# A change to a kernel

A Trainium2 kernel in raw Bass. Each change is traced through the code before it is run; then its result is given, and at the end why.

## The inputs

From the reference program:

~~~python
kernel_name = 'mk_seq_preln_d2_jaxref_r4_506c82'
~~~

The reference program's inputs, by name, type and shape:

~~~text
L0_attn_x: float32 [1, 4096, 256]
L0_attn_ln1_w: float32 [4, 256]
L0_attn_ln1_b: float32 [4, 256]
L0_attn_attn_w: float32 [4, 256, 768]
L0_attn_attn_b: float32 [4, 768]
L0_attn_aproj_w: float32 [4, 256, 256]
L0_attn_aproj_b: float32 [4, 256]
L0_attn_ln2_w: float32 [4, 256]
L0_attn_ln2_b: float32 [4, 256]
L0_attn_fc_w: float32 [4, 256, 1024]
L0_attn_fc_b: float32 [4, 1024]
L0_attn_mproj_w: float32 [4, 1024, 256]
L0_attn_mproj_b: float32 [4, 256]
L0_ffn_router_w: float32 [256, 8]
L0_ffn_router_b: float32 [8]
L0_ffn_expert_w: float32 [8, 256, 256]
L0_ffn_expert_b: float32 [8, 256]
L1_attn_u_w: float32 [512, 256]
L1_attn_u_b: float32 [512]
L1_attn_v_w: float32 [512, 256]
L1_attn_v_b: float32 [512]
L1_attn_o_w: float32 [256, 512]
L1_attn_o_b: float32 [256]
L1_attn_t_zero: float32 [8, 1]
L1_attn_t_pos: float32 [8, 511]
L1_ffn_Wr: float32 [256, 8]
L1_ffn_br: float32 [8]
L1_ffn_ln_g: float32 [256]
L1_ffn_ln_b: float32 [256]
L1_ffn_W1: float32 [8, 256, 1024]
L1_ffn_b1: float32 [8, 1024]
L1_ffn_W2: float32 [8, 1024, 256]
L1_ffn_b2: float32 [8, 256]
~~~

## The kernel

This version passes the check below. Parts that the changes do not touch are left out, as marked.

~~~python
from contextlib import ExitStack
import concourse.bass as bass
from concourse import mybir
F32 = mybir.dt.float32
ALU = mybir.AluOpType
ACT = mybir.ActivationFunctionType
AX_X = mybir.AxisListType.X
P = 128
S = 4096
E = 256
EH = E // P
L = 4
H = 16
HD = E // H
QW = 3 * HD
CT = 4
CW = CT * P
NC = S // CW
NT = S // P
NG = L * NC
F = 4 * E
FC = F // P
NX = 8
D1 = 512
MC = D1 // P
XW = 2 * EH * F
# ... lines 27 to 32 stand in the diff
TURN = 0.15915494309189535
ROUND = 12582912.0
TWO_PI = 6.2831845
def shape_constants():
    import numpy as np
    h = np.arange(H)
    base = np.zeros((H, H))
    for k in range(H // 2 + 1):
        g = np.sqrt(1 / H) if k in (0, H // 2) else np.sqrt(2 / H)
        base[:, k] = g * np.cos(2 * np.pi * h * k / H)
        if 0 < k < H // 2:
            base[:, H // 2 + k] = g * np.sin(2 * np.pi * h * k / H)
    one = np.float32
    k = np.fft.fftfreq(H).astype(one)[[*range(H // 2 + 1), *range(1, H // 2)]]
    ks = np.fft.fftfreq(S).astype(one)[:, None, None]
    km = np.sqrt(ks ** 2 + k[None, :, None] ** 2 + k[None, None, :] ** 2 + one(1e-10))
    filt = np.cos(np.arctan(np.log(km + one(1e-10)).astype(np.float64))).reshape(S, E)
    lam = np.arange(S, dtype=one) / one(S)
    t = np.arange(S, dtype=one) * one(0.1)
# ... lines 52 to 54 left out
    return {
        "c_heads": np.kron(base, base).astype(one),
        "c_filter": np.ascontiguousarray(scale.reshape(P, EH, S)).astype(one),
        "c_low": np.triu(np.ones((P, P)), 1).astype(one),
        "c_slot": np.arange(SLOTS).astype(one),
        "c_token": np.arange(S).reshape(NC, P, CT).transpose(1, 0, 2).reshape(P, NT).astype(one),
        "c_fill": np.tile(np.array([0] * (2 * E + 1) + [S] + [0] * (PAY - 2 * E - 2)), (P, 1)).astype(one),
# ... lines 62 to 64 left out
def attention(nc, d, x, ident, bank, order, filled):
    with ExitStack() as ctx:
        def sb(name, *shape):
            return ctx.enter_context(nc.sbuf_tensor(name, [P, *shape], F32))
        filt = sb("filt", 2, EH, CW)
# ... lines 70 to 73 left out
        mp_w = sb("mp_w", FC, E)
# ... lines 75 to 77 left out
        fc_b = sb("fc_b", FC)
# ... lines 79 to 81 left out
        xt1 = sb("xt1", EH, CW)
        xt2 = sb("xt2", EH, CW)
# ... lines 84 to 86 left out
        whole = sb("whole", 2, 2, H, QW)
# ... lines 88 to 92 left out
        ham_t = sb("ham_t", EH, CW)
        coef = sb("coef", EH, CW)
        hid = sb("hid", FC, CW)
# ... lines 96 to 105 left out
        names = """x_in0 x_rest ident_in heads_in ap_in filt_in0 filt_in1 at_w_in ln1_in at_s_in fc_w_in mp_w_in mp_s_in
            before_in back_pe back_act t1_pe t1_act qkv_pe qkv_act added biased pool_step prep cosd
            ham_step ham_done third_step third_done turn_step whole_done tp_pe tp_act r_pe filt_dve g_pe res1 var1 rs1_pool ln1_done var2 rs2_pool
            ln2_done t2_pe t2_act fc_pe gelu mm_pe res2 pb_done mb_done eps held_pool held_sp zeroed""".split()
        s = {n: ctx.enter_context(nc.semaphore(n)) for n in names}
# ... lines 111 to 137 left out
        block = ctx.enter_context(nc.Block())
        @block.sync
        def _(sp):
            def by_channel(to, name, l, done):
                sp.dma_start(to, d[name][l].rearrange("(k p) -> p k", p=P),
                             allow_slow_non_contiguous=True).then_inc(s[done], 16)
            def matrix(to, name, l, done):
                sp.dma_start(to, d[name][l].rearrange("(k p) n -> p k n", p=P)).then_inc(s[done], 16)
# ... lines 146 to 165 left out
            def load_before(g, parity, start):
# ... lines 167 to 170 left out
                first = qkv[0:1, 0, 1:HW1, :] if start else qkv[P - 1:P, CT * (1 - parity) + CT - 1, 1:HW1, :]
                sp.dma_start(dif[0:1, 0, 0, :, :], first).then_inc(s["before_in"], 16)
            def load_filter(g, c, parity):
                hold(sp, s["filt_dve"], g - 1)
                sp.dma_start(filt[:, parity, :, :], d["c_filter"][:, :, bass.ds(CW * c, CW)]).then_inc(s[f"filt_in{parity}"], 16)
# ... lines 176 to 178 left out
            def layer(l, last):
                for c in range(NC):
                    if c == 3 and not (isinstance(l, int) and l == 0):
                        hold(sp, s["fc_pe"], FC * NC * l)
                        hold(sp, s["gelu"], FC * NC * l)
# ... lines 184 to 194 left out
            for l in range(L):
                sp.dma_start(hid[:, 2 * l:2 * l + 2, 0:E],
# ... lines 197 to 207 left out
        def _(pe):
            def turn(rows_of, done):
                for e in range(EH):
                    for t in range(CT):
                        mm = pe.transpose(bank[e][:, t * P:(t + 1) * P], rows_of[:, t, e * P:(e + 1) * P], ident[:, :])
                mm.then_inc(s[done], 1)
            def compose_back():
                pe.wait_ge(s["heads_in"], 16)
                pe.wait_ge(s["ap_in"], 16 * L)
                for l in range(L):
                    for e in range(EH):
                        for k in range(EH):
                            mm = pe.matmul(bank[2 + l][:, e * E:(e + 1) * E], heads[:, k, e * P:(e + 1) * P],
                                           hid[:, 2 * l + k, 0:E], start=(k == 0), stop=(k == EH - 1))
                mm.then_inc(s["back_pe"], 1)
            def step(n, parity):
# ... lines 224 to 227 left out
                if on(n):
# ... lines 229 to 231 left out
                    for t in range(CT):
                        for j in range(2):
                            if t:
                                after(pe, s["qkv_act"], 8 * n + (2 * t + j - 1))
                            for k in range(EH):
                                mm = pe.matmul(bank[6 + j][:, 0:W2], xt1[:, k, t * P:(t + 1) * P],
                                               at_w[:, k, W2 * j:W2 * j + W2], start=(k == 0), stop=(k == EH - 1))
                            mm.then_inc(s["qkv_pe"], 1)
# ... lines 240 to 243 left out
                if on(n - 2):
# ... lines 245 to 249 left out
                    for e in range(EH):
                        for k in range(EH):
                            mm = pe.matmul(bank[6 + e][:, :], heads[:, k, e * P:(e + 1) * P], ham_t[:, k, :],
                                           start=(k == 0), stop=(k == EH - 1))
                    mm.then_inc(s["r_pe"], 1)
                if on(n - 3):
# ... lines 256 to 258 left out
                    for f in range(FC):
                        if f > 1:
                            after(pe, s["gelu"], FC * (n - 3) + (f - 1))
                        for k in range(EH):
                            mm = pe.matmul(bank[2 + f % 2][:, :], fc_w[:, k, f * P:(f + 1) * P], xt2[:, k, :],
                                           start=(k == 0), stop=(k == EH - 1))
                        mm.then_inc(s["fc_pe"], 1)
# ... lines 266 to 274 left out
                if on(n - 3):
                    after(pe, s["gelu"], FC * (n - 2))
                if on(n - 2):
                    after(pe, s["filt_dve"], n - 1)
                    for b in range(2):
                        for t in range(2):
                            at = (2 * b + t) * P
                            for k in range(EH):
                                mm = pe.matmul(bank[2 + b][:, t * E:(t + 1) * E], coef[:, k, at:at + P],
                                               back_w[:, bass.ds((n - 2) // NC, 1), k, :].rearrange("p l e -> p (l e)"),
                                               start=(k == 0), stop=(k == EH - 1))
                    mm.then_inc(s["g_pe"], 1)
                if on(n - 3):
                    after(pe, s["mp_w_in"], 16 * ((n - 3) // NC + 1))
                    after(pe, s["res2"], n - 3)
                    for b in range(2):
                        for t in range(2):
                            at = (2 * b + t) * P
                            for f in range(FC):
                                mm = pe.matmul(bank[4 + b][:, t * E:(t + 1) * E], hid[:, f, at:at + P],
                                               mp_w[:, f, :], start=(f == 0), stop=(f == FC - 1))
                        mm.then_inc(s["mm_pe"], 1)
# ... lines 297 to 299 left out
        def _(act):
            def turned(ln, to, done):
                for e in range(EH):
                    ins = nc.scalar.activation(to[:, e, :], bank[e][:, :], ACT.Identity,
                                               bias=ln[:, 1, e:e + 1], scale=ln[:, 0, e:e + 1])
                ins.then_inc(s[done], 1)
            def whole_turns(g, b, parity):
                i = 2 * g + b
                a = CT * parity + 2 * b
                to = turns1[:, :, :, :] if b else cosv[:, 0, :, :, :]
# ... lines 310 to 315 left out
                nc.scalar.activation(to, qkv[:, a:a + 2, 1:HW1, :], ACT.Identity, scale=TURN,
                                     bias=quarter[:, 0:1]).then_inc(k, 1)
                act.wait_ge(k, 2 * i + 1)
                nc.scalar.activation(whole[:, b, :, :, :], to, ACT.Identity,
                                     bias=up_to_whole[:, 0:1]).then_inc(k, 1)
                act.wait_ge(k, 2 * i + 2)
                nc.scalar.activation(whole[:, b, :, :, :], whole[:, b, :, :, :], ACT.Identity,
# ... lines 323 to 327 left out
            def step(n, parity):
                if on(n - 2):
                    after(act, s["tp_pe"], n - 1)
                    for e in range(EH):
                        ins = nc.scalar.activation(ham_t[:, e, :], bank[e][:, :], ACT.Copy)
                    ins.then_inc(s["tp_act"], 1)
                if on(n):
                    after(act, s["ham_done"], 2 * (n - 1))
                    for t in range(CT):
                        for j in range(2):
                            after(act, s["qkv_pe"], 8 * n + (2 * t + j + 1))
                            to = qkv[:, CT * parity + t, 1 + 8 * j:9 + 8 * j, :]
                            nc.scalar.activation(to.rearrange("p h w -> p (h w)"), bank[6 + j][:, 0:W2],
                                                 ACT.Copy).then_inc(s["qkv_act"], 1)
# ... lines 342 to 351 left out
                if on(n - 3):
                    for f in range(FC):
                        after(act, s["fc_pe"], FC * (n - 3) + (f + 1))
                        if f == 0:
                            after(act, s["mm_pe"], 2 * (n - 3))
                        nc.scalar.activation(hid[:, f, :], bank[2 + f % 2][:, :], ACT.Gelu,
# ... lines 358 to 366 left out
                if isinstance(n, int) and n == 1:
                    act.wait_ge(s["back_pe"], 1)
                    for l in range(L):
                        ins = nc.scalar.activation(back_w[:, l, :, :].rearrange("p k n -> p (k n)"),
                                                   bank[2 + l][:, :], ACT.Copy)
# ... lines 372 to 375 left out
        def _(pool):
            def minus(o, a, b):
                return nc.gpsimd.tensor_tensor(o, a, b, ALU.subtract)
# ... lines 379 to 382 left out
            def prep(i, b, parity):
# ... lines 384 to 393 left out
                minus(cosv[:, b, :, :, :], turns, whole[:, b, :, :, :]).then_inc(s["prep"], 1)
            def third_part(g, b, parity):
                i = 2 * g + b
                B, C = quaternions(b, parity)[1:]
                to, other = third[:, b, :, :, :], term[:, :, :, :]
# ... lines 399 to 403 left out
                nc.gpsimd.tensor_tensor(to, B[0], C[3], ALU.mult).then_inc(k, 1)
                for j, (p, q, f) in enumerate(((B[2], C[1], ALU.add), (B[3], C[0], ALU.subtract), (None, None, ALU.add))):
                    hold(pool, k, 5 * i + (2 * j + 1))
                    ins = nc.gpsimd.tensor_tensor(to, to, other, f)
# ... lines 408 to 419 left out
            def step(n, parity):
# ... lines 421 to 434 left out
                if on(n):
                    hold(pool, s["at_s_in"], 32 * (n // NC + 1))
                    for t in range(CT):
# ... lines 438 to 440 left out
                        plus(rows_of, rows_of, at_b[:, :]).then_inc(s["added"], 1)
                        hold(pool, s["added"], CT * n + (t + 1))
# ... lines 443 to 460 left out
            for to, v in ((half, -0.5), (quarter, 0.25), (up_to_whole, ROUND), (down_again, -ROUND)):
                nc.gpsimd.memset(to[:, :], v).then_inc(s["zeroed"], 1)
# ... lines 463 to 465 left out
        def _(dve):
# ... lines 467 to 476 left out
            def norm(g, to, mv, rs, done=None):
                for t in range(CT):
                    ins = nc.vector.tensor_scalar(to(t), tile(g, t), mv[:, t, 0:1], rs[:, t:t + 1],
                                                  ALU.subtract, ALU.mult)
# ... lines 481 to 488 left out
            def hamilton(g, b, parity):
# ... lines 490 to 493 left out
                to = ham[:, 2 * b:2 * b + 2, :].rearrange("p t (h d) -> p t h d", h=H)
                t0 = hb[0][:, :, :, :]
                u, v, z, acc, w = [hb[j][:, :, :, :] for j in range(1, 6)]
                mul, add, sub = ALU.mult, ALU.add, ALU.subtract
# ... lines 498 to 517 left out
                op(to, A[0], acc, mul)
# ... lines 519 to 528 left out
                op(to, to, acc, sub, 19)
                op(v, v, u, add, 20)
                op(to, to, z, sub, 22)
                op(v, A[2], v, mul, 23)
                dve.wait_ge(s["ham_step"], base + 26)
                nc.vector.tensor_tensor(to, to, v, sub).then_inc(s["ham_done"], 1)
# ... lines 535 to 557 left out
                        ins = nc.vector.tensor_tensor(
                            coef[:, e, :], bank[6 + e][:, :],
                            filt[:, parity, e, :], ALU.mult)
                    ins.then_inc(s["filt_dve"], 1)
                if on(n + 1):
                    after(dve, s["rs1_pool"], 2 * (n + 2) if first_norm else n + 2 + NC)
                    after(dve, s["t1_pe"], n + 1)
                    after(dve, s["t2_pe"], n - 2)
                    norm(n + 1, lambda t: xn[:, t, :], mv1, rs1, "ln1_done")
                if on(n - 1):
                    hamilton(n - 1, 1, 1 - parity)
                if on(n - 2):
                    after(dve, s["pb_done"], n - 1)
                    after(dve, s["g_pe"], n - 1)
                    add_banks(n - 2, 2, "res1", lambda b: None)
                    stats(n - 2, mv2, "var2")
            steps(dve, step)
def tail(nc, d, out, x, ident, bank, order, filled):
# ... lines 576 to 588 stand in the diff
        w1 = arena[:, 0:NX * XW].rearrange("p (x w) -> p x w", x=NX)[:, :, 0:EH * F].rearrange("p x (k f) -> p x k f", k=EH)
        w2 = arena[:, 0:NX * XW].rearrange("p (x w) -> p x w", x=NX)[:, :, EH * F:].rearrange("p x (f n) -> p x f n", f=FC)
        eb = sb("eb", CT, E)
        ub = sb("ub", MC)
        vb = sb("vb", MC)
        tz = sb("tz", MC)
        ob = sb("ob", E)
        rw = sb("rw", 2, EH, NX)
        rb = sb("rb", 2, NX)
# ... lines 598 to 606 stand in the diff
        ve = sb("ve2", NT)
        sc = [sb(f"sc{i}", NT) for i in range(5)]
        half = sb("half2", 3, NT)
        lg = sb("lg", NT, NX)
        ex = sb("ex", NT, NX)
        pick = sb("pick", NT, NX)
        mg = sb("mg", NT, NX)
        mx = sb("mx", NT)
        gate = sb("gate", NT)
        low = sb("low", P)
        ones = sb("ones", P)
        count = sb("count", NX)
        tiles = sb("tiles", NX)
        ends = [sb("ends0", NX), sb("ends1", NX)]
        owner = sb("owner", SLOTS)
        slot_no = sb("slot_no", SLOTS)
        token = sb("token", NT)
        dest = sb("dest", NT)
        dest_i = ctx.enter_context(nc.sbuf_tensor("dest_i", [P, NT], I32))
# ... lines 626 to 632 stand in the diff
            xs_pe xs_act hr_pe hr_dve ht_pe ht_act y_pe y_dve out0 out1 held3""".split()
        s = {n: ctx.enter_context(nc.semaphore("f_" + n)) for n in names}
# ... lines 635 to 641 stand in the diff
        xn_t = hid[:, 4, 0:EH * P].rearrange("p (k n) -> p k n", k=EH)
        y_b = hid[:, 5, 0:E]
        ge = hid[:, 6, 0:SLOTS * NX].rearrange("p (n x) -> p n x", x=NX)
        b2 = rt[:, :, :, :].rearrange("p a k n -> p (a k n)").rearrange("p (x e) -> p x e", x=NX)
        in_n = [rows[:, 0, b, :] for b in range(2)]
        in_r = [rows[:, b, 2:4, :].rearrange("p t e -> p (t e)")[:, 0:PAY - E] for b in range(2)]
        res = [rows[:, 1, b, :] for b in range(2)]
        tok = [toki[:, b:b + 1] for b in range(2)]
        xc = x[:, :, :].rearrange("p (c t) e -> p c t e", t=CT)
        def after(eng, what, value):
            if not isinstance(value, int) or value > 0:
                eng.wait_ge(what, value)
        def slots(eng, step):
            for n in range(-1, 4):
                step(n, n % 2, n // 2)
            with eng.Fori(2, SLOTS // 2 - 1) as pair:
                for b in range(2):
                    step(2 * pair + b, b, pair)
            for n in range(SLOTS - 2, SLOTS + 1):
                step(n, n % 2, n // 2)
        block = ctx.enter_context(nc.Block())
        def load(eng, e, done):
            eng.dma_start(w1[:, e, :, :], d["L1_ffn_W1"][e].rearrange("(k p) f -> p k f", p=P)).then_inc(s[done], 16)
            eng.dma_start(w2[:, e, :, :], d["L1_ffn_W2"][e].rearrange("(k p) f -> p k f", p=P)).then_inc(s[done], 16)
        @block.sync
        def _(sp):
            for c in range(NC):
                sp.dma_start(x0[:, c], x_in[:, c]).then_inc(s[f"x0_in{c}"], 16)
            for i, (w, b) in enumerate((("L0_ffn_router_w", "L0_ffn_router_b"), ("L1_ffn_Wr", "L1_ffn_br"))):
                sp.dma_start(rw[:, i, :, :], d[w].rearrange("(k p) n -> p k n", p=P)).then_inc(s["rw_in"], 16)
# ... lines 672 to 682 stand in the diff
            heads = d["L1_attn_t_zero"].rearrange("(m h) o -> h (m o)", h=2)
            for h in range(2):
                sp.dma_start(tz[64 * h:64 * h + 64, :], heads[h].partition_broadcast(64), allow_slow_non_contiguous=True).then_inc(s["at_in"], 16)
            sp.dma_start(ob[:, :], d["L1_attn_o_b"].partition_broadcast(P)).then_inc(s["at_in"], 16)
            for i, name in enumerate(("L1_ffn_ln_g", "L1_ffn_ln_b")):
                sp.dma_start(lng[:, i, :], d[name].rearrange("(k p) -> p k", p=P), allow_slow_non_contiguous=True).then_inc(s["e2_in"], 16)
            sp.dma_start(b1[:, :, :], d["L1_ffn_b1"].rearrange("x (f p) -> p x f", p=P), allow_slow_non_contiguous=True).then_inc(s["e2_in"], 16)
            sp.dma_start(low[:, :], d["c_low"]).then_inc(s["const_in"], 16)
            sp.dma_start(slot_no[:, :], d["c_slot"].partition_broadcast(P)).then_inc(s["const_in"], 16)
            sp.dma_start(token[:, :], d["c_token"]).then_inc(s["const_in"], 16)
            sp.wait_ge(s["ex_pe"], NT)
            for e in range(NX // 2):
                if e == 2:
                    sp.wait_ge(s["o_pe"], NC)
                    sp.wait_ge(s["logits"], 2 * NC)
                load(sp, e, "w_in")
                sp.wait_ge(s["w_in"], 32 * (e + 1))
            sp.dma_start(b2, d["L1_ffn_b2"].rearrange("x e -> (x e)").partition_broadcast(P)).then_inc(s["b2_in"], 16)
            def fetch(n, b, first):
                if not first:
# ... lines 703 to 705 left out
                if not first:
                    sp.wait_ge(s["y_dve"], n - 1)
                    sp.sem_inc(s["held3"], 1)
                sp.dma_start(in_r[b], order[bass.ds(P * n, P), E:PAY]).then_inc(s[f"r_in{b}"], 16)
# ... lines 710 to 716 left out
        def _(pe):
            def turn(kind, c, of):
                pe.wait_ge(s["rows_" + kind], c + 1)
                before = {"a": [("a", c)], "b": [("a", NC), ("b", c), ("c", c - 3)],
                          "c": [("b", min(c + 4, NC)), ("c", c)]}[kind]
                for other, count in before:
                    after(pe, s["evac_" + other], count)
                for e in range(EH):
                    for t in range(CT):
                        mm = pe.transpose(bank[e][:, t * P:(t + 1) * P], of(t)[:, e * P:(e + 1) * P], ident[:, :])
                mm.then_inc(s["turned_" + kind], 1)
            def route(i, c, of):
                pe.wait_ge(s["evac_" + "ac"[i]], c + 1)
                for t in range(CT):
                    for k in range(EH):
                        mm = pe.matmul(bank[2 if i == 0 else 5][:, NX * (CT * c + t):NX * (CT * c + t + 1)],
                                       of[:, k, t * P:(t + 1) * P], rw[:, i, k, :], start=(k == 0), stop=(k == EH - 1))
                mm.then_inc(s["logits"], 1)
            def biases():
                pe.wait_ge(s["picked"], 1)
                for c in range(NC):
                    mm = pe.transpose(bank[c // 4][0:NX * CT, P * (c % 4):P * (c % 4 + 1)],
                                      mg[:, CT * c:CT * c + CT, :].rearrange("p t x -> p (t x)"), ident[:, :])
                mm.then_inc(s["mgt_pe"], 1)
                pe.wait_ge(s["mgt_act"], 1)
                for c in range(NC):
                    if c > 2:
                        pe.wait_ge(s["bias_dve"], c - 2)
                    for t in range(CT):
                        mm = pe.matmul(bank[2 + 2 * (c % 3) + t // 2][:, (t % 2) * E:(t % 2 + 1) * E],
                                       mgt[0:NX * CT, P * c:P * c + P], eb[0:NX * CT, t, :], start=True, stop=True)
                    mm.then_inc(s["bias_pe"], 1)
            pe.wait_ge(s["rw_in"], 16 * 5)
# ... lines 750 to 771 stand in the diff
                if c:
                    pe.wait_ge(s["o_dve"], c)
                for t in range(CT):
                    for m in range(MC):
                        mm = pe.matmul(bank[6 + t // 2][:, (t % 2) * E:(t % 2 + 1) * E], su[:, m, t * P:(t + 1) * P],
                                       ow[:, m, :], start=(m == 0), stop=(m == MC - 1))
                mm.then_inc(s["o_pe"], 1)
            def route_c(c):
                turn("c", c, lambda t: pay[:, CT * c + t, 0:E])
                route(1, c, rt_c)
            for c in range(NC):
# ... lines 783 to 798 stand in the diff
            route_c(NC - 3)
            project(NC - 1)
            route_c(NC - 2)
            route_c(NC - 1)
            pe.wait_ge(s["picked"], 2)
            pe.wait_ge(s["const_in"], 48)
            pe.wait_ge(s["u_act"], 8 * NC)
            pe.wait_ge(s["o_dve"], NC)
            picked = pick[:, :, :].rearrange("p t x -> p (t x)")
            pe.matmul(bank[4][:, 0:NT * NX], low[:, :], picked, start=True, stop=True)
            pe.matmul(bank[3][:, 0:NT * NX], ones[:, :], picked, start=True, stop=True).then_inc(s["ranks_pe"], 1)
            def expert(n):
                return pe.value_load(owner_i[0:1, bass.ds(n, 1)], min_val=0, max_val=NX - 1)
            def step(n, b, pair):
                up = not isinstance(n, int) or 0 <= n < SLOTS
                down = not isinstance(n, int) or n > 0
                if up:
                    e = expert(n)
                if down:
                    e_down = expert(n - 1)
                if up:
# ... lines 820 to 822 left out
                    for q in range(2):
                        for k in range(EH):
                            mm = pe.matmul(bank[1 + q][:, :], xn_t[:, k, :],
                                           w1[:, bass.ds(e, 1), k, 512 * q:512 * q + 512].rearrange("p x f -> p (x f)"),
                                           start=(k == 0), stop=(k == EH - 1))
                    mm.then_inc(s["hr_pe"], 1)
                if not isinstance(n, int) or n + 1 < SLOTS:
                    after(pe, s[f"n_in{1 - b}"], 16 * (pair + (b + 1)))
                    after(pe, s["xs_act"], n + 1)
                    for k in range(EH):
                        mm = pe.transpose(bank[0][:, k * P:(k + 1) * P], in_n[1 - b][:, k * P:(k + 1) * P], ident[:, :])
                    mm.then_inc(s["xs_pe"], 1)
                if down:
                    after(pe, s["ht_act"], n)
                    after(pe, s["y_dve"], n - 1)
                    for f in range(FC):
                        mm = pe.matmul(bank[5][:, 0:E], h_t[:, f, :], w2[:, bass.ds(e_down, 1), f, :].rearrange("p x n -> p (x n)"),
                                       start=(f == 0), stop=(f == FC - 1))
                    mm.then_inc(s["y_pe"], 1)
                if up:
                    after(pe, s["hr_dve"], n + 1)
                    after(pe, s["ht_act"], n)
                    for f in range(FC):
                        mm = pe.transpose(bank[3 + f // 4][:, (f % 4) * P:(f % 4 + 1) * P], h_rows[:, f * P:(f + 1) * P], ident[:, :])
                    mm.then_inc(s["ht_pe"], 1)
            pe.wait_ge(s["owners"], 1)
# ... lines 849 to 880 stand in the diff
                    act.wait_ge(s["u_pe"], 8 * c + q + 1)
                    to, b = ((su, ub), (sv, vb))[q % 2]
                    nc.scalar.activation(to[:, q // 2, :], bank[2 + (8 * c + q) % 3][:, :], ACT.Silu,
                                         bias=b[:, q // 2:q // 2 + 1]).then_inc(s["u_act"], 1)
                if c > 2:
                    evac_c(c - 3)
            for c in range(NC - 3, NC):
                evac_c(c)
            act.wait_ge(s["e2_in"], 48)
            softmax(1)
            def step(n, b, pair):
                if not isinstance(n, int) or n + 1 < SLOTS:
                    after(act, s["xs_pe"], n + 2)
                    after(act, s["hr_pe"], n + 1)
                    for k in range(EH):
                        ins = nc.scalar.activation(xn_t[:, k, :], bank[0][:, k * P:(k + 1) * P], ACT.Identity,
                                                   bias=lng[:, 1, k:k + 1], scale=lng[:, 0, k:k + 1])
                    ins.then_inc(s["xs_act"], 1)
                if not isinstance(n, int) or 0 <= n < SLOTS:
# ... lines 900 to 902 left out
                    for f in range(FC):
# ... lines 904 to 910 left out
        def _(pool):
# ... lines 912 to 923 left out
            for i, v in enumerate((-0.5, 0.5, -1.0)):
# ... lines 925 to 927 left out
            def add_in(c):
                pool.wait_ge(s[f"x0_in{c}"], 16)
                nc.gpsimd.tensor_tensor(xc[:, c], xc[:, c], x0[:, c], ALU.add).then_inc(s["added"], 1)
            def small(kind, c):
                now = slice(CT * c, CT * c + CT)
# ... lines 933 to 935 left out
                pool.wait_ge(s["moments_" + kind], c + 1)
                plus(v, var, EPS)
                if kind == "a":
                    last = nc.gpsimd.tensor_tensor(rstd, v, half[:, 0, now], ALU.pow)
                elif kind == "b":
# ... lines 941 to 946 left out
                    plus(a, rstd, 1.0)
                    times(b, rstd, mean)
                    last = nc.gpsimd.tensor_scalar(b, b, -1.0, 1.0, ALU.mult, ALU.mult)
                else:
                    power(rstd, v, half[:, 0, now])
                    times(v, rstd, rstd)
                    times(v, v, var)
                    plus(v, v, EPS)
                    power(t, v, half[:, 0, now])
                    times(t, t, rstd)
                    last = nc.gpsimd.tensor_tensor(ir, v, half[:, 1, now], ALU.pow)
                last.then_inc(s["small_" + kind], 1)
            def add_ob(c):
                pool.wait_ge(s["ahead"], c + 1)
                nc.gpsimd.tensor_tensor(xc[:, c], xc[:, c], ob[:, :].unsqueeze(1).broadcast_to([P, CT, E]),
                                        ALU.add).then_inc(s["ob_done"], 1)
            add_in(0)
            for c in range(NC):
# ... lines 965 to 970 stand in the diff
            add_ob(0)
            for c in range(NC):
                if c + 1 < NC:
                    add_ob(c + 1)
                small("c", c)
            pool.wait_ge(filled, 16 * SLOTS)
            pool.wait_ge(s["dest_done"], 1)
            for i in range(NT):
                nc.gpsimd.indirect_dma_start(order, bass.IndirectOffsetOnAxis(dest_i[:, i:i + 1], 0), pay[:, i, :], None,
                                             bounds_check=SLOTS * P - 1, oob_is_err=False).then_inc(s["sent"], 16)
            pool.wait_ge(s["sent"], 16 * NT)
            pool.wait_ge(s["w_in"], 32 * (NX // 2))
            for e in range(NX // 2, NX):
                load(pool, e, "w_late")
                pool.wait_ge(s["w_late"], 32 * (e - NX // 2 + 1))
                pool.sem_inc(s["w_in"], 32)
            def step(n, b, pair):
                if isinstance(n, int) and not 0 < n <= SLOTS:
# ... lines 989 to 992 left out
                nc.gpsimd.indirect_dma_start(out_rows, bass.IndirectOffsetOnAxis(tok[1 - b], 0), res[1 - b], None,
                                             bounds_check=S - 1, oob_is_err=False).then_inc(s[f"out{1 - b}"], 16)
# ... lines 995 to 998 left out
        def _(dve):
# ... lines 1000 to 1008 left out
            def norm(kind, c, scale):
                dve.wait_ge(s["small_" + kind], c + 1)
                if kind == "a":
                    after(dve, s["turned_a"], c - 1)
                else:
                    dve.wait_ge(s["turned_a"], NC)
                    after(dve, s["turned_b"], c - 1)
                for t in range(CT):
                    i = CT * c + t
                    ins = V.tensor_scalar(rows[:, c % 2, t, :], x[:, i, :], mv[:, i, 0:1], scale[:, i:i + 1],
                                          ALU.subtract, ALU.mult)
                ins.then_inc(s["rows_" + kind], 1)
            def choose(i):
# ... lines 1022 to 1033 left out
                V.tensor_tensor(lg[:, :, :], lg[:, :, :], mx[:, :].unsqueeze(2).broadcast_to([P, NT, NX]), ALU.subtract).then_inc(s["expd"], 1)
# ... lines 1035 to 1041 left out
                V.tensor_tensor(pick[:, :, :], pick[:, :, :], mx[:, :].unsqueeze(2).broadcast_to([P, NT, NX]), ALU.is_equal)
                dve.wait_ge(s["expd"], 2 * i + 2)
                V.tensor_reduce(gate[:, :], ex[:, :, :], AX_X, ALU.add)
                dve.drain()
                V.reciprocal(gate[:, :], gate[:, :])
                dve.drain()
                V.tensor_tensor(mg[:, :, :], pick[:, :, :], gate[:, :].unsqueeze(2).broadcast_to([P, NT, NX]), ALU.mult).then_inc(s["picked"], 1)
            def add(c, b0, wait=None):
                for b in range(2):
                    part = xc[:, c, 2 * b:2 * b + 2, :].rearrange("p t e -> p (t e)")
                    ins = V.tensor_tensor(part, part, bank[b0 + b][:, :], ALU.add)
                return ins
            def moments(c):
                dve.wait_ge(s["added"], c + 1)
                stats(c).then_inc(s["moments_a"], 1)
            moments(0)
            for c in range(NC):
                if c + 1 < NC:
                    moments(c + 1)
# ... lines 1061 to 1066 stand in the diff
            def norm_b(c):
                norm("b", c, sc[1])
                for t in range(CT):
                    i = CT * c + t
                    ins = V.tensor_scalar(x[:, i, :], x[:, i, :], sc[2][:, i:i + 1], sc[3][:, i:i + 1], ALU.mult, ALU.add)
                ins.then_inc(s["ahead"], 1)
            def gated(c):
                dve.wait_ge(s["u_act"], 8 * (c + 1))
                for m in range(MC):
                    ins = V.scalar_tensor_tensor(out=su[:, m, :], in0=sv[:, m, :], scalar=tz[:, m:m + 1], in1=su[:, m, :],
                                                 op0=ALU.mult, op1=ALU.mult)
                ins.then_inc(s["prod"], 1)
            def result(c):
                dve.wait_ge(s["ob_done"], c + 1)
                dve.wait_ge(s["o_pe"], c + 1)
                for b in range(2):
                    a = CT * c + 2 * b
                    ins = V.tensor_tensor(pay[:, a:a + 2, E:2 * E], x[:, a:a + 2, :],
                                          bank[6 + b][:, :].rearrange("p (t e) -> p t e", t=2), ALU.add)
                ins.then_inc(s["o_dve"], 1)
                stats(c, lambda i: pay[:, i, E:2 * E]).then_inc(s["moments_c"], 1)
            def norm_c(c):
                dve.wait_ge(s["small_c"], c + 1)
                for t in range(CT):
                    i = CT * c + t
                    ins = V.tensor_scalar(pay[:, i, 0:E], pay[:, i, E:2 * E], mv[:, i, 0:1], sc[1][:, i:i + 1],
# ... lines 1093 to 1098 stand in the diff
                    ins = V.scalar_tensor_tensor(out=x[:, i, :], in0=bank[4 * (i % 2) + e // 2][:, (e % 2) * E:(e % 2 + 1) * E],
                                                 scalar=mg[:, i, e:e + 1], in1=x[:, i, :], op0=ALU.mult, op1=ALU.add)
                ins.then_inc(s["ex_dve"], 1)
                if i % CT == CT - 1:
                    stats(i // CT).then_inc(s["moments_b"], 1)
                if i == 2 * CT - 1:
# ... lines 1105 to 1110 stand in the diff
                    result(c - 1)
                if c > 1:
                    norm_c(c - 2)
                gated(c)
            result(NC - 1)
            norm_c(NC - 2)
            norm_c(NC - 1)
            choose(1)
            dve.wait_ge(s["const_in"], 48)
            V.tensor_copy(pay[:, :, 2 * E:2 * E + 1], gate[:, :].unsqueeze(2))
            V.tensor_copy(pay[:, :, 2 * E + 1:2 * E + 2], token[:, :].unsqueeze(2))
            V.memset(pay[:, :, 2 * E + 2:PAY], 0.0)
            dve.wait_ge(s["ranks_pe"], 1)
            per_tile = bank[3][:, 0:NT * NX].rearrange("p (t x) -> p t x", x=NX)
            V.memset(lg[:, 0:1, :], 0.0)
            V.tensor_copy(lg[:, 1:NT, :], per_tile[:, 0:NT - 1, :])
            dve.drain()
            a, b = lg, ex
# ... lines 1129 to 1138 left out
            V.tensor_scalar(tiles[:, :], tiles[:, :], ROUND, ROUND, ALU.add, ALU.subtract)
# ... lines 1140 to 1147 left out
            V.tensor_tensor(v[:, :], end[:, :], tiles[:, :], ALU.subtract)
# ... lines 1149 to 1184 left out
def program(nc, d, out):
    with ExitStack() as ctx:
        x = ctx.enter_context(nc.sbuf_tensor("x", [P, NT, E], F32))
        ident = ctx.enter_context(nc.sbuf_tensor("ident", [P, P], F32))
        bank = [ctx.enter_context(nc.psum_tensor(f"bank{i}", [P, 512], F32)) for i in range(8)]
        order = nc.dram_tensor("order", [SLOTS * P, PAY], F32).ap()
        filled = ctx.enter_context(nc.semaphore("filled"))
        attention(nc, d, x, ident, bank, order, filled)
        tail(nc, d, out, x, ident, bank, order, filled)
_INS = ["L0_attn_x", "L0_attn_ln1_w", "L0_attn_ln1_b", "L0_attn_attn_w", "L0_attn_attn_b", "L0_attn_aproj_w",
        "L0_attn_aproj_b", "L0_attn_ln2_w", "L0_attn_ln2_b", "L0_attn_fc_w", "L0_attn_fc_b", "L0_attn_mproj_w",
        "L0_attn_mproj_b", "L0_ffn_router_w", "L0_ffn_router_b", "L0_ffn_expert_w", "L0_ffn_expert_b",
        "L1_attn_u_w", "L1_attn_u_b", "L1_attn_v_w", "L1_attn_v_b", "L1_attn_o_w", "L1_attn_o_b",
        "L1_attn_t_zero", "L1_ffn_Wr", "L1_ffn_br", "L1_ffn_ln_g", "L1_ffn_ln_b", "L1_ffn_W1", "L1_ffn_b1",
        "L1_ffn_W2", "L1_ffn_b2"]
_TURNED = ["L1_attn_u_w", "L1_attn_v_w", "L1_attn_o_w"]
_SHAPE = (1, S, E)
def kernel(**inputs):
# ... lines 1203 to 1211 left out
    for name, a in arrays.items():
        aps[name] = nc.dram_tensor(name, a.shape, mybir.dt.from_np(a.dtype), kind="ExternalInput").ap()
    out = nc.dram_tensor("out", _SHAPE, F32, kind="ExternalOutput").ap()
# ... lines 1215 to 1217 left out
~~~

## The check

Each version is built for the chip and then run in the instruction-level simulator with its race detector on. The run must end, and the outputs must be finite and agree with the reference within bounds. A version can fail by a data race, a semaphore race, a deadlock, NaN or inf, wrong values, a read of memory that it has not written, or a refusal by the build. The simulator fills memory that was never written with NaN and refuses most reads of bytes that still belong to an earlier tile.

## Change 1, to the kernel above

~~~diff
--- before.py
+++ after.py
@@ -27,6 +27,7 @@
 PAY = 2 * E + 4
 SLOTS = NT + NX
 I32 = mybir.dt.int32
+F32R = mybir.dt.float32r
 HW1 = H + 1
 W2 = 3 * E // 2
 EPS = 1e-5
@@ -576,13 +577,31 @@
     with ExitStack() as ctx:
         def sb(name, *shape):
             return ctx.enter_context(nc.sbuf_tensor(name, [P, *shape], F32))
-        arena = sb("arena", NX // 2 * XW + NT * PAY)
-        xt = arena[:, 0:EH * S].rearrange("p (k s) -> p k s", k=EH)
+        def shared(name, *shape):
+            with nc.sbuf_tensor(name, [P, *shape], F32) as t:
+                return t
+        def sbr(name, *shape):
+            return ctx.enter_context(nc.sbuf_tensor(name, [P, *shape], F32R))
+        arena = shared("arena", NX // 2 * XW + NT * PAY)
+        xt_hi = sbr("xt_hi_parts", NC, EH, CW)
+        ew_lo = sbr("ew_lo_parts", EH, NX * E)
+        uv_lo = sbr("uv_lo_parts", 2, EH, D1)
+        sb("arena_gap0", NX // 2 * XW - NC * EH * CW - EH * NX * E - 2 * EH * D1)
+        xt_lo = sbr("xt_lo_parts", NC, EH, CW)
+        sb("arena_gap1", (NT - CT) * PAY - NC * EH * CW)
+        uv_hi = sbr("uv_hi_parts", 2, EH, D1)
+        sb("arena_gap2", CT * PAY - 2 * EH * D1)
+        def whole(at, n, pattern, **sizes):
+            return arena[:, at:at + n].rearrange(pattern, **sizes)
+        xt_whole = whole(NX // 2 * XW, NC * EH * CW, "p (c k s) -> p c k s", c=NC, k=EH)
+        xt_hi_whole = whole(0, NC * EH * CW, "p (c k s) -> p c k s", c=NC, k=EH)
+        xt = (xt_hi, xt_lo)
         a0 = EH * S
-        ew = arena[:, a0:a0 + EH * NX * E].rearrange("p (k x n) -> p k x n", k=EH, x=NX)
+        ew_whole = whole(a0, EH * NX * E, "p (k x n) -> p k (x n)", k=EH, x=NX)
         a0 += EH * NX * E
-        uw, vw = (arena[:, a0 + i * EH * D1:a0 + (i + 1) * EH * D1].rearrange("p (k n) -> p k n", k=EH)
-                  for i in range(2))
+        uv_whole = whole(a0, 2 * EH * D1, "p (w k n) -> p w k n", w=2, k=EH)
+        uv_hi_whole = whole(NX // 2 * XW + (NT - CT) * PAY, 2 * EH * D1, "p (w k n) -> p w k n", w=2, k=EH)
+        uv = (uv_hi, uv_lo)
         ow = arena[:, a0 + 2 * EH * D1:a0 + 2 * EH * D1 + MC * E].rearrange("p (k n) -> p k n", k=MC)
         x0 = arena[:, NX // 2 * XW:NX // 2 * XW + NT * E].rearrange("p (c t e) -> p c t e", c=NC, t=CT)
         pay = arena[:, NX // 2 * XW:].rearrange("p (i w) -> p i w", w=PAY)
@@ -598,9 +617,11 @@
         prio = sb("prio", NX)
         lng = sb("lng", 2, EH)
         b1 = sb("b1", NX, FC)
-        rt = sb("rt", 2, EH, CW)
+        rt = shared("rt", 2, EH, CW)
+        rt_hi = sbr("rt_hi_parts", 2, EH, CW)
         rows = sb("rows", 2, CT, E)
-        hid = sb("hid2", FC, CW)
+        hid = shared("hid2", FC, CW)
+        ew_hi = sbr("ew_hi_parts", EH, NX * E)
         su, sv = hid[:, 0:MC, :], hid[:, MC:2 * MC, :]
         stat = sb("stat2", CT, 6)
         mv = sb("mv", NT, 2)
@@ -626,7 +647,7 @@
         toki = ctx.enter_context(nc.sbuf_tensor("toki", [P, 2], I32))
         owner_i = ctx.enter_context(nc.sbuf_tensor("owner_i", [1, SLOTS], I32))
         names = """x0_in0 x0_in1 x0_in2 x0_in3 x0_in4 x0_in5 x0_in6 x0_in7 added ew_in rw_in at_in e2_in moments_a moments_b moments_c small_a small_b small_c rows_a rows_b rows_c
-            turned_a turned_b turned_c evac_a evac_b evac_c
+            ew_hi ew_lo xt_lo uv_hi uv_lo rt_lo turned_a turned_b turned_c evac_a evac_b evac_c
             logits eb_in zero picked expd mgt_pe mgt_act bias_pe bias_dve ex_pe ex_dve held2
             pool2 u_pe u_act prod o_pe o_dve ahead ob_done
             w_late w_in b2_in const_in ranks_pe dest_done owners sent n_in0 n_in1 r_in0 r_in1
@@ -635,7 +656,12 @@
         by_row = "b (c p t) e -> p (b c) t e"
         x_in = d["L0_attn_x"].rearrange(by_row, p=P, t=CT)
         out_rows = out.rearrange("b s e -> (b s) e")
-        mgt = hid[:, 0:2, :].rearrange("p f n -> p (f n)")
+        ew_hi_whole = hid[:, :, :].rearrange("p f n -> p (f n)").rearrange("p (k n) -> p k n", k=EH)
+        ew = (ew_hi, ew_lo)
+        rt_hi_whole = rt[:, :, :, :]
+        rt_whole = whole(EH * S + EH * CW, 2 * EH * CW, "p (b k n) -> p b k n", b=2, k=EH)
+        rt_lo = ew_lo[:, :, :].rearrange("p k n -> p (k n)")[:, EH * CW:3 * EH * CW].rearrange("p (b k n) -> p b k n", b=2, k=EH)
+        mgt = rt[:, 0, :, :].rearrange("p k n -> p (k n)")
         rt_c = arena[:, EH * S:EH * S + EH * CW].rearrange("p (k n) -> p k n", k=EH)
         h_rows = hid[:, 0:2, :].rearrange("p f n -> p (f n)")
         h_t = hid[:, 2:4, :].rearrange("p f n -> p (f n)").rearrange("p (f n) -> p f n", f=FC)
@@ -672,11 +698,12 @@
                 sp.dma_start(rb[:, i, :], d[b].partition_broadcast(P)).then_inc(s["rw_in"], 16)
             sp.dma_start(prio[:, :], d["c_prio"].partition_broadcast(P)).then_inc(s["rw_in"], 16)
             for k in range(EH):
-                sp.dma_start(ew[:, k, :, :], d["L0_ffn_expert_w"][:, k * P:(k + 1) * P, :].rearrange("x p n -> p x n")).then_inc(s["ew_in"], 16)
+                sp.dma_start(ew_whole[:, k, :].rearrange("p (x n) -> p x n", x=NX),
+                             d["L0_ffn_expert_w"][:, k * P:(k + 1) * P, :].rearrange("x p n -> p x n")).then_inc(s["ew_in"], 16)
             sp.wait_ge(s["zero"], 1)
             for t in range(CT):
                 sp.dma_start(eb[NX * t:NX * t + NX, t, :], d["L0_ffn_expert_b"]).then_inc(s["eb_in"], 16)
-            for to, name in ((uw, "L1_attn_u_w"), (vw, "L1_attn_v_w"), (ow, "L1_attn_o_w")):
+            for to, name in ((uv_whole[:, 0], "L1_attn_u_w"), (uv_whole[:, 1], "L1_attn_v_w"), (ow, "L1_attn_o_w")):
                 sp.dma_start(to[:, :, :], d[name].rearrange("(k p) n -> p k n", p=P)).then_inc(s["at_in"], 16)
             for to, name in ((ub, "L1_attn_u_b"), (vb, "L1_attn_v_b")):
                 sp.dma_start(to[:, :], d[name].rearrange("(k p) -> p k", p=P), allow_slow_non_contiguous=True).then_inc(s["at_in"], 16)
@@ -750,22 +777,28 @@
             for c in range(NC):
                 turn("a", c, lambda t: rows[:, c % 2, t, :])
                 if c:
-                    route(0, c - 1, xt[:, :, CW * (c - 1):CW * c])
-            route(0, NC - 1, xt[:, :, CW * (NC - 1):CW * NC])
+                    route(0, c - 1, xt_whole[:, c - 1])
+            route(0, NC - 1, xt_whole[:, NC - 1])
             pe.wait_ge(s["eb_in"], 16 * CT)
             biases()
-            pe.wait_ge(s["ew_in"], 32)
+            pe.wait_ge(s["ew_lo"], 1)
             pe.wait_ge(s["bias_dve"], NC)
             for i in range(NT):
+                if i % CT == 0:
+                    pe.wait_ge(s["xt_lo"], i // CT + 1)
                 if i > 1:
                     pe.wait_ge(s["ex_dve"], i - 1)
                 for q in range(4):
+                    to, cols = bank[4 * (i % 2) + q][:, :], slice(512 * q, 512 * q + 512)
                     for k in range(EH):
-                        mm = pe.matmul(bank[4 * (i % 2) + q][:, :], xt[:, k, P * i:P * i + P],
-                                       ew[:, k, 2 * q:2 * q + 2, :].rearrange("p x n -> p (x n)"),
-                                       start=(k == 0), stop=(k == EH - 1))
+                        a = [part[:, i // CT, k, P * (i % CT):P * (i % CT + 1)] for part in xt]
+                        w = [part[:, k, cols] for part in ew]
+                        pe.matmul(to, a[0], w[0], start=(k == 0), stop=False)
+                        pe.matmul(to, a[0], w[1], start=False, stop=False)
+                        mm = pe.matmul(to, a[1], w[0], start=False, stop=(k == EH - 1))
                 mm.then_inc(s["ex_pe"], 1)
             pe.wait_ge(s["at_in"], 16 * 8)
+            pe.wait_ge(s["uv_lo"], 1)
             pe.wait_ge(s["ex_dve"], NT)
             def project(c):
                 pe.wait_ge(s["prod"], c + 1)
@@ -783,16 +816,20 @@
                 turn("b", c, lambda t: rows[:, c % 2, t, :])
                 if c:
                     project(c - 1)
-                pe.wait_ge(s["evac_b"], c + 1)
+                pe.wait_ge(s["rt_lo"], c + 1)
                 for m in range(MC):
-                    for j, w in enumerate((uw, vw)):
+                    for j in range(2):
                         q = 2 * m + j
                         n = 8 * c + q
                         if n >= 3:
                             pe.wait_ge(s["u_act"], n - 2)
+                        to = bank[2 + n % 3][:, :]
                         for k in range(EH):
-                            mm = pe.matmul(bank[2 + n % 3][:, :], w[:, k, m * P:(m + 1) * P],
-                                           rt[:, c % 2, k, :], start=(k == 0), stop=(k == EH - 1))
+                            w = [part[:, j, k, m * P:(m + 1) * P] for part in uv]
+                            a = [part[:, c % 2, k, :] for part in (rt_hi, rt_lo)]
+                            pe.matmul(to, w[0], a[0], start=(k == 0), stop=False)
+                            pe.matmul(to, w[0], a[1], start=False, stop=False)
+                            mm = pe.matmul(to, w[1], a[0], start=False, stop=(k == EH - 1))
                         mm.then_inc(s["u_pe"], 1)
                 if c > 2:
                     route_c(c - 3)
@@ -849,32 +886,40 @@
             slots(pe, step)
         @block.scalar
         def _(act):
-            def evac(kind, c, to):
+            def evac(kind, c, *to):
                 act.wait_ge(s["turned_" + kind], c + 1)
                 for e in range(EH):
-                    ins = nc.scalar.activation(to(e), bank[e][:, :], ACT.Copy)
+                    for place in to:
+                        ins = nc.scalar.activation(place[:, e, :], bank[e][:, :], ACT.Copy)
                 ins.then_inc(s["evac_" + kind], 1)
             def softmax(i):
                 act.wait_ge(s["expd"], 2 * i + 1)
                 nc.scalar.activation(ex[:, :, :], lg[:, :, :], ACT.Exp).then_inc(s["expd"], 1)
             for c in range(NC):
-                evac("a", c, lambda e: xt[:, e, CW * c:CW * c + CW])
+                act.wait_ge(s["added"], c + 1)
+                evac("a", c, xt_hi[:, c], xt_whole[:, c])
+                if c == 3:
+                    act.wait_ge(s["ew_in"], 32)
+                    nc.scalar.activation(ew_hi[:, :, :], ew_whole, ACT.Copy).then_inc(s["ew_hi"], 1)
             softmax(0)
             act.wait_ge(s["mgt_pe"], 1)
             for b in range(2):
                 ins = nc.scalar.activation(mgt[0:NX * CT, 512 * b:512 * b + 512], bank[b][0:NX * CT, :], ACT.Copy)
             ins.then_inc(s["mgt_act"], 1)
             act.wait_ge(s["at_in"], 16 * 8)
+            act.wait_ge(s["added"], NC)
+            nc.scalar.activation(uv_hi[:, :, :, :], uv_whole, ACT.Copy).then_inc(s["uv_hi"], 1)
+            act.wait_ge(s["at_in"], 16 * 8)
             act.wait_ge(s["ex_pe"], NT)
             act.wait_ge(s["bias_pe"], NC)
             def evac_c(c):
                 if c:
                     act.wait_ge(s["logits"], NC + c)
-                evac("c", c, lambda e: rt_c[:, e, :])
+                evac("c", c, rt_c)
             for c in range(NC):
                 if c > 1:
                     act.wait_ge(s["u_pe"], 8 * (c - 1))
-                evac("b", c, lambda e: rt[:, c % 2, e, :])
+                evac("b", c, rt_hi[:, c % 2], rt_whole[:, c % 2])
                 for q in range(8):
                     if q == 0 and c:
                         act.wait_ge(s["o_pe"], c)
@@ -965,6 +1010,12 @@
                 if c + 1 < NC:
                     add_in(c + 1)
                 small("a", c)
+            def rest(to, whole, first):
+                return nc.gpsimd.tensor_tensor(to, whole, first, ALU.subtract)
+            pool.wait_ge(s["ew_hi"], 1)
+            rest(ew_lo[:, :, :], ew_whole, ew_hi_whole).then_inc(s["ew_lo"], 1)
+            pool.wait_ge(s["uv_hi"], 1)
+            rest(uv_lo[:, :, :, :], uv_whole, uv_hi_whole).then_inc(s["uv_lo"], 1)
             for c in range(NC):
                 small("b", c)
             pool.wait_ge(s["at_in"], 16 * 8)
@@ -1061,6 +1112,10 @@
                 norm("a", c, sc[0])
             dve.wait_ge(s["rw_in"], 80)
             choose(0)
+            def split_rows(c):
+                V.tensor_tensor(xt_lo[:, c], xt_whole[:, c], xt_hi_whole[:, c], ALU.subtract).then_inc(s["xt_lo"], 1)
+            split_rows(0)
+            split_rows(1)
             for c in range(NC):
                 dve.wait_ge(s["bias_pe"], c + 1)
                 add(c, 2 + 2 * (c % 3)).then_inc(s["bias_dve"], 1)
@@ -1093,6 +1148,8 @@
                                           ALU.subtract, ALU.mult)
                 ins.then_inc(s["rows_c"], 1)
             for i in range(NT):
+                if i % CT == 0 and i // CT + 2 < NC:
+                    split_rows(i // CT + 2)
                 dve.wait_ge(s["ex_pe"], i + 1)
                 for e in range(NX):
                     dve.drain()
@@ -1105,6 +1162,8 @@
                     norm_b(0)
             dve.wait_ge(s["at_in"], 16 * 8)
             for c in range(NC):
+                dve.wait_ge(s["evac_b"], c + 1)
+                V.tensor_tensor(rt_lo[:, c % 2], rt_whole[:, c % 2], rt_hi_whole[:, c % 2], ALU.subtract).then_inc(s["rt_lo"], 1)
                 if c + 1 < NC:
                     norm_b(c + 1)
                 if c:
~~~

### Trace

1. Inventory of the diff.
 - F32R is added. `shared` enters and leaves a tensor context, so the following `sbr` tensors lie over `arena`, `rt` and `hid`.
 - The arena views give way to xt_hi/xt_lo, ew_lo, uv_lo/uv_hi, plus `*_whole` F32 views.
 - `mgt` moves from `hid` to `rt`. rt_whole/rt_lo lie in the ew_lo range.
 - Six semaphores are added: ew_hi, ew_lo, xt_lo, uv_hi, uv_lo, rt_lo.
 - SP: destinations are now ew_whole and uv_whole.
 - PE: three products per k for experts (banks 0-7) and for u/v (banks 2-4), with new waits.
 - ACT: evac writes one or two places, and copies ew_hi and uv_hi.
 - Pool: subtracts ew_lo and uv_lo. DVE: split_rows and the rt_lo subtract.

2. Address sums, in floats. XW = 4096, so NX//2*XW = 16384; NT*PAY = 32*516 = 16512; arena = 32896. In order: xt_hi 8192 (0..8192), ew_lo 4096 (to 12288), uv_lo 2048 (to 14336), gap0 = 16384-8192-4096-2048 = 2048 (to 16384), xt_lo 8192 (to 24576), gap1 = 28*516-8192 = 6256 (to 30832), uv_hi 2048 (to 32880), gap2 = 2064-2048 = 16 (to 32896). The total equals arena exactly. rt and rt_hi are both 2048; hid and ew_hi both 4096. Live space does not grow.

3. Do the whole views match their parts? xt_whole starts at 16384, as xt_lo does. ew_whole is at 8192 = ew_lo; uv_whole at 12288 = uv_lo; uv_hi_whole at 16384+14448 = 30832 = uv_hi. rt_whole is at 8192+1024 = 9216, and rt_lo is ew_lo flat 1024:3072, also 9216..11264. `ow` is 14336..15360, inside gap0. Each subtraction is therefore in place at equal element offsets, with the same c/k/s order.

4. Does xt_whole destroy x0, which also starts at 16384? Both use 1024 floats per c. ACT has `act.wait_ge(s["added"], c + 1)` before evac a, and add_in(c) increments added after reading x0[:, c]. For c=0, 3 and 7 the written 1024 floats are those already consumed. The x0 load of that chunk is ordered through x0_in{c}. That closes it.

5. split_rows(0) follows choose(0), which takes the logits; its wait for them is in an omitted line, but it cannot form a result for `picked` without them. ACT completes xt_hi and xt_whole before the evac_a increment, since the increment is on the last of four in-order copies.

6. Expert weights. At c == 3 ACT waits ew_in 32 (two DMAs, 16 each) and writes ew_hi over hid. mgt no longer sits there, and su/sv are written only after ex_pe NT. Pool waits ew_hi 1 and writes ew_lo in place; PE waits ew_lo 1. The DMA, both readers and the writer form a chain.

7. Can PE starve on xt_lo? i=0 needs 1, i=4 needs 2, both supplied before the bias loop. i=8 needs 3, supplied by split_rows(2) at DVE i=0; i=28 needs 8, supplied at DVE i=20. PE at i=8 needs ex_dve 7 anyway. DVE waits on no later PE step before each split. No cycle.

8. The mgt move: rt[:, 0] has 2*512 = 1024 columns, as P*NC = 1024 asks. ACT writes it after mgt_pe. ACT overwrites rt with rt_hi only after `bias_pe` NC. Every read of mgt is complete by then.

9. uv. at_in reaches 128: three weights, two biases, two tz halves, ob. ACT waits 128, copies to uv_hi; Pool waits uv_hi, subtracts into uv_lo; PE waits uv_lo. Does Pool's wait block something needed by ACT? ACT reaches uv_hi after softmax(0) and mgt_act, which need choose(0) and PE biases; Pool's small("a") work comes earlier. small("b") is first awaited by DVE at i = 7, where norm_b(0) stands, and the Pool wait does not depend on it. No cycle.

10. The rt loop. c=0: PE turns b after rows_b 1, ACT writes rt_hi[0] and rt_whole[0] after ex_pe NT, DVE waits evac_b 1 and increments rt_lo, PE waits rt_lo 1. c=2: ACT waits u_pe 8, so PE has finished with slot 0; those matmuls followed rt_lo 1, so DVE's reads are finished too. c=7: ACT waits u_pe 48, covering c=5. Slot reuse is ordered.

11. Does DVE's earlier wait deadlock? At c it waits evac_b c+1, needing turned_b c+1, which needs rows_b c+1: norm_b(c) was issued in DVE trip c-1. ACT's preceding trip c-1 waits o_pe c-1, from project(c-2) in PE trip c-1. That needs gated(c-2) in DVE trip c-2 and, for the output banks, result(c-2), reached in DVE trip c-1 after evac_b c. That evac precedes ACT's o_pe wait. Its evac_c(c-4) needs route_c(c-4), with norm_c(c-4) done earlier. At c=7 the same holds. The cycle does not form.

12. rt_whole and rt_c use old ew_lo bytes: 9216..11264 and 8192..9216. Both are written after ex_pe NT. The load of e=2 covers 8192..12288 and waits o_pe NC and logits 2*NC. Loads e=0,1 touch only xt_hi, after ex_pe NT. e=3 takes uv_lo after the same o_pe wait.

13. pay overlays xt_lo and uv_hi. result(0) writes 16384.. after the ex phase. uv_hi occupies pay rows 28-31 only; result(7) waits o_pe 8, behind all u/v matmuls. result(6) ends at 30832, the first uv_hi word.

14. Operand legality and values. Each matmul pairs F32R with F32R. hi parts are written through F32R names by ACT, lo parts by DVE or Pool through F32R names; all lie in SBUF, so Pool touches no PSUM. Outputs stay 512 fp32, one bank. start is set once, at k=0's first product, and stop on the last of six. hi*hi + hi*lo + lo*hi drops only lo*lo, far below the hi rounding. The Trainium skill does not state the F32R rounding width, but the residual is taken against the actual stored hi bytes.

15. Weighing. The riskiest access is DVE's and PE's use of rt slots over former ew_lo bytes, closed by ex_pe NT, `u_pe` 8*(c-1) and rt_lo c+1. The remaining exposure is the builder's view of tensors used after their context closed and unprinted uses of the moved views. No printed line yields a fault; the forecast is a pass.

Verdict before the run: it passes the check (chance of passing: 83 in 100).

### Result

The version read memory that it had not written, or went out of bounds.

~~~text
RuntimeError: Attempt to read data for sbuf tensor hid2 (id: 72) accessed memory that's potentially conflicting with
  - ew_hi_parts (line 584, 
~~~

## Trying a fix

The message refuses a read made through `hid2` over bytes held by `ew_hi_parts`; line 584 is the return in `sbr`, id 72 belongs to `hid2`, and the text is cut after the first name. ACT at `c == 3` writes those bytes through `ew_hi`. Pool waits for `ew_hi` and then reads them as `ew_hi_whole`, a view of `hid`. The order is right, but the tensor named by the reader is not the one that wrote. Step 3 compared addresses only. Earlier reads of `xt_whole` and `ew_whole` name `arena`, which also wrote them. The change's `*_hi_whole` views set this off. Each residual must read its hi part under the writer's name. Swapping the subtraction operand does that and keeps the rounding writes. `xt_hi_whole`, `uv_hi_whole` and `rt_hi_whole` repeat the slip and are mended too.

~~~diff
--- before.py
+++ after.py
@@ -1014,7 +1014,7 @@
                 return nc.gpsimd.tensor_tensor(to, whole, first, ALU.subtract)
             pool.wait_ge(s["ew_hi"], 1)
-            rest(ew_lo[:, :, :], ew_whole, ew_hi_whole).then_inc(s["ew_lo"], 1)
+            rest(ew_lo[:, :, :], ew_whole, ew_hi[:, :, :]).then_inc(s["ew_lo"], 1)
             pool.wait_ge(s["uv_hi"], 1)
-            rest(uv_lo[:, :, :, :], uv_whole, uv_hi_whole).then_inc(s["uv_lo"], 1)
+            rest(uv_lo[:, :, :, :], uv_whole, uv_hi[:, :, :, :]).then_inc(s["uv_lo"], 1)
             for c in range(NC):
                 small("b", c)
@@ -1114,5 +1114,5 @@
             choose(0)
             def split_rows(c):
-                V.tensor_tensor(xt_lo[:, c], xt_whole[:, c], xt_hi_whole[:, c], ALU.subtract).then_inc(s["xt_lo"], 1)
+                V.tensor_tensor(xt_lo[:, c], xt_whole[:, c], xt_hi[:, c], ALU.subtract).then_inc(s["xt_lo"], 1)
             split_rows(0)
             split_rows(1)
@@ -1164,5 +1164,5 @@
             for c in range(NC):
                 dve.wait_ge(s["evac_b"], c + 1)
-                V.tensor_tensor(rt_lo[:, c % 2], rt_whole[:, c % 2], rt_hi_whole[:, c % 2], ALU.subtract).then_inc(s["rt_lo"], 1)
+                V.tensor_tensor(rt_lo[:, c % 2], rt_whole[:, c % 2], rt_hi[:, c % 2], ALU.subtract).then_inc(s["rt_lo"], 1)
                 if c + 1 < NC:
                     norm_b(c + 1)
~~~

All four residuals now read the hi part through the tensor that ACT wrote, while each whole value is read through `arena`, its last writer. Shapes, addresses, waits and counts stay the same, and no space is added. The new risk is an F32R input beside an F32 input in `tensor_tensor` on Pool and DVE. A later overlay of `pay`, `rt_lo` or `rt_whole` may also hide a second fault, though each is written before it is read. Chance of passing: 80 in 100.

The patched version passed the check.

The run confirms that naming the writing tensor lifts the refusal and that mixed F32 and F32R inputs pass, though it was not on a chip. The subtractions use the same bytes under the same waits as before, so the patch quiets the check and gives up no part of the change or overlap. The `xt_hi`, `uv_hi` and `rt_hi` operands were never tried alone. The four `*_hi_whole` definitions remain, now without a printed use, and can go.

## Why change 1 failed

The rule comes from the message and the check: most reads under one SBUF tensor's name are refused where the bytes were last written under another's that shares them. Before the change nothing was allocated over `hid` inside `tail`, so each printed use of it wrote and read under one name.

The repair names the same bytes under the same waits and changes no data. Only the checker objects. The increment sits on the ACT copy itself, and the Trainium skill's PSUM page says engine-attached updates fire on completion, so a chip would read the finished hi part.

The trace in hindsight. Step 3 asked "Do the whole views match their parts?" and closed on equal offsets and order, taking equal addresses to be enough. Step 14 noted that "hi parts are written through F32R names" but never set the reader's name beside the writer's. Step 6 followed `ew_hi` into the Pool subtraction without noting that its operand was `ew_hi_whole`, a view of `hid`. The check's text warns that reads are refused by which tile the bytes belong to (it speaks of an earlier tile; here the owner is the tensor allocated later). Step 15 mentioned tensors used after their context closed, yet dismissed the point without tracing one read. Its sentence "No printed line yields a fault" is false: the printed Pool subtraction that reads `ew_hi_whole` is the read that the check refuses.

Step 11 has a wrong index. `project(c-2)` waits for `o_dve` c-2, which `result(c-3)` supplies in DVE trip c-2, not `result(c-2)` in trip c-1. The conclusion that no cycle forms still holds. Step 13 also gives row boundaries where it speaks of writes: `result` writes only columns `E:2 * E` of each `pay` row, so `result(0)` starts at 16640 and `result(6)` ends at 30828, four floats below `uv_hi`. Its conclusion stands as well.

To carry over. When a change lays a second SBUF tensor over a first, for a new dtype or for any other reason, list for each read the tensor name of the last writer as well as the address. For most reads, equal bytes and a correct semaphore do not satisfy this simulator when the names differ.
